# Input loading by quarters with two semaphores per ring slot, paced issue of the loads on the sync queue, and a single statistics shuffle for every pair

A Trainium2 kernel in raw Bass, reviewed for correctness before it was run.

## The reference

~~~python
import numpy as np
import jax
import jax.numpy as jnp
def _softmax(x, axis=-1):
    return jax.nn.softmax(x, axis=axis)
def _gelu(x):
    return jax.nn.gelu(x, approximate=True)
def _silu(x):
    return jax.nn.silu(x)
def _sigmoid(x):
    return jax.nn.sigmoid(x)
def _layernorm(x, axis=-1, eps=1e-05):
    m = jnp.mean(x, axis=axis, keepdims=True)
    v = jnp.var(x, axis=axis, keepdims=True)
    return (x - m) / jnp.sqrt(v + eps)
def _scatter_add(tgt, idx, src, axis=0):
    return tgt.at[idx].add(src)
def _segment_sum(src, seg, n):
    return jax.ops.segment_sum(src, seg, n)
kernel_name = 'mk_conv_preact_d1_conv_nchw256_r4_735293'
def setup_inputs(seed: int=0):
    np.random.seed(seed)
    _w = jnp.asarray
    def _rec_inputs():
        import jax
        import jax.numpy as jnp
        _gk = jax.random.key(seed)
        x = -0.0002091 + 1 * jax.random.normal(jax.random.fold_in(_gk, 1), (32, 64, 56, 56), jnp.float32)
        return x
    x = _rec_inputs()
    def _L0_conv_setup():
        import jax, jax.numpy as jnp
        import numpy as np
        B, CIN, COUT, H, W, K, KH, KW = (32, 64, 64, 56, 56, 4, 3, 3)
        STRIDE, PAD = ((1, 1), [(1, 1), (1, 1)])
        key = jax.random.key(seed)
        ks = jax.random.split(key, 8)
        s_w = 1.0 / np.sqrt(CIN * KH * KW)
        return {'x': jax.random.normal(ks[0], (B, CIN, H, W), jnp.float32), 'weight': jax.random.normal(ks[1], (K, COUT, CIN, KH, KW), jnp.float32) * s_w, 'bias': jax.random.normal(ks[2], (K, COUT), jnp.float32) * s_w, 'fc1_w': jax.random.normal(ks[3], (K, CIN), jnp.float32) / np.sqrt(CIN), 'fc1_b': jax.random.normal(ks[4], (K,), jnp.float32) * 0.01, 'fc2_w': jax.random.normal(ks[5], (K, K), jnp.float32) / np.sqrt(K), 'fc2_b': jax.random.normal(ks[6], (K,), jnp.float32) * 0.01}
    _L0_conv_all = _L0_conv_setup()
    _L0_conv_in = {k: v for k, v in _L0_conv_all.items() if k in ('weight', 'bias', 'fc1_w', 'fc1_b', 'fc2_w', 'fc2_b')}
    del _L0_conv_all
    return {'x': x, 'L0_conv_weight': _L0_conv_in['weight'], 'L0_conv_bias': _L0_conv_in['bias'], 'L0_conv_fc1_w': _L0_conv_in['fc1_w'], 'L0_conv_fc1_b': _L0_conv_in['fc1_b'], 'L0_conv_fc2_w': _L0_conv_in['fc2_w'], 'L0_conv_fc2_b': _L0_conv_in['fc2_b']}
def reference(x, L0_conv_weight, L0_conv_bias, L0_conv_fc1_w, L0_conv_fc1_b, L0_conv_fc2_w, L0_conv_fc2_b):
    import jax
    import jax.numpy as jnp
    def _L0_conv_ref(x, weight, bias, fc1_w, fc1_b, fc2_w, fc2_b):
        import jax, jax.numpy as jnp
        import numpy as np
        B, CIN, COUT, H, W, K, KH, KW = (32, 64, 64, 56, 56, 4, 3, 3)
        STRIDE, PAD = ((1, 1), [(1, 1), (1, 1)])
        pooled = x.mean(axis=(2, 3))
        a = jax.nn.relu(jnp.einsum('bc,kc->bk', pooled, fc1_w) + fc1_b)
        att = jax.nn.softmax(jnp.einsum('bk,jk->bj', a, fc2_w) + fc2_b, axis=1)
        agg_w = jnp.einsum('bk,koihw->boihw', att, weight)
        agg_b = att @ bias
        def conv_one(xi, wi):
            return jax.lax.conv_general_dilated(xi[None], wi, window_strides=STRIDE, padding=PAD, dimension_numbers=('NCHW', 'OIHW', 'NCHW'))[0]
        out = jax.vmap(conv_one)(x, agg_w)
        return out + agg_b[:, :, None, None]
    def _gn(v, G=32, eps=1e-05):
        B_, C_, H_, W_ = v.shape
        g = v.reshape(B_, G, C_ // G, H_, W_)
        m = jnp.mean(g, axis=(2, 3, 4), keepdims=True)
        s = jnp.var(g, axis=(2, 3, 4), keepdims=True)
        return ((g - m) / jnp.sqrt(s + eps)).reshape(v.shape)
    def _ln_c(v, eps=1e-06):
        m = jnp.mean(v, axis=1, keepdims=True)
        s = jnp.var(v, axis=1, keepdims=True)
        return (v - m) / jnp.sqrt(s + eps)
    def _ln_t(v, eps=1e-05):
        m = jnp.mean(v, axis=-1, keepdims=True)
        s = jnp.var(v, axis=-1, keepdims=True)
        return (v - m) / jnp.sqrt(s + eps)
    def _to_tokens(v):
        B_, C_, H_, W_ = v.shape
        return v.reshape(B_, C_, H_ * W_).transpose(0, 2, 1)
    def _from_tokens(t, like):
        B_, C_, H_, W_ = like.shape
        return t.transpose(0, 2, 1).reshape(B_, C_, H_, W_)
    x = x + _L0_conv_ref(_gn(x), L0_conv_weight, L0_conv_bias, L0_conv_fc1_w, L0_conv_fc1_b, L0_conv_fc2_w, L0_conv_fc2_b)
    return x
_drawn_inputs = setup_inputs
def setup_inputs(seed=0):
    import zlib
    import numpy as np
    out = dict(_drawn_inputs(seed))
    spreads = {}
    factors = {'L0_conv_bias': 3.014,
     'L0_conv_fc1_w': 8.0,
     'L0_conv_fc1_b': 8.0,
     'L0_conv_fc2_w': 8.0,
     'L0_conv_fc2_b': 8.0}
    for name, (base, spread) in spreads.items():
        noise = np.random.default_rng([zlib.crc32(name.encode()), seed]).standard_normal(out[name].shape)
        drawn = base * np.exp(spread * noise) if base else spread * noise
        out[name] = jnp.asarray(drawn.astype(out[name].dtype))
    for name, factor in factors.items():
        out[name] = (out[name] * factor).astype(out[name].dtype)
    return out
~~~

## The kernel before

This version passed the check below.

Parts that the change does not touch are left out, as marked.

~~~python
import concourse.bass as bass
from concourse import mybir
from concourse.alu_op_type import AluOpType as ALU
from contextlib import ExitStack
B, C, H, W, K, TAPS = 32, 64, 56, 56, 4, 9
PAIRS = B // 2
P = 2 * C
PIX = H * W
CENTRE = 4
REGION = H // 2
ROWS = 7
GROUPS = REGION // ROWS
GN = ROWS * W
HALF = REGION * W
SLOTS = 3
SPLIT = HALF + 2 * GN + W
LAST_ROWS = (8, 8, 7, 5)
TAP_ORDERS = ((4, 3, 5, 0, 1, 2, 6, 7, 8), (4, 3, 5, 6, 7, 8, 0, 1, 2))
CHUNK = 448
CHUNKS = PIX // CHUNK
PIECES = ((0, 2), (2, 4), (4, 6), (6, 7))
PIECE_OF = (0, 0, 1, 1, 2, 2, 3)
GATE = 1
XSCALE = 512.0
WLIMIT = 32768.0
EPS = 1e-5
ROOT_BITS = float(0x5F3759DF)
DOWN = 2.0 ** -40
FC1, BIAS, B1, FC2 = 0, K, 2 * K, 3 * K
SMALL = FC2 + K * (K + 1)
ONE, RANGE, WEIGHTS = K, K + 1, K + 2
SUMS = K + 2
TURNED = (2, 3, 0, 1)
X_RING = 4
WARM_PRODUCTS = (38, 8, 10, 5, 5, 4, 3)
EARLY = 4
GROUPED = 8
SUMS_AT = ((1, 2, 6), (1, 2, 2), (1, 2, 2), (1, 1, 8), (1, 0, 8), (1, 0, 1), (0, 2, 6), (0, 2, 4), (1, 0, 2))
SUMS_LATER = (1, 0, TAPS)
LED = 7
PART_ORDER = ((0, 0), (0, 1), (1, 0), (1, 1), (0, 2), (1, 2), (2, 0), (2, 1), (2, 2))
PARTS = tuple(slice(3 * row * C, 3 * (row + 1) * C) for row in (1, 0, 2))
def band(p, g, r):
    rows = LAST_ROWS if p == PAIRS - 1 else GROUPS * (ROWS,)
    at = sum(rows[:g])
    if r == 0:
        row = rows[-1] + at if g < GROUPS - 1 else 0
    else:
        row = REGION + at
    return row, rows[g], at * W
def mixed(p):
    return len(PARTS) * min(p + 1, EARLY) + (1 + p + 1 - EARLY if p >= EARLY else 0)
def mixtures(p):
    return len(PARTS) * min(p + 1, EARLY) + max(0, p + 1 - EARLY)
def shares(p, n=0):
    return n * K - max(0, n - 2) if p == 0 else K * (mixtures(p - 1) + n) - 1
def lows(p):
    return p + len(PARTS)
def dynamic_conv(nc, x, w_t, small, out):
    fp32, fp16 = mybir.dt.float32, mybir.dt.float16
    ACT, AX = mybir.ActivationFunctionType, mybir.AxisListType
    x_d = x.rearrange("(p i) c h w -> p (i c) (h w)", i=2)
    out_d = out.rearrange("(p i) c h w -> p (i c) (h w)", i=2)
    ctx = ExitStack()
    with ctx:
        def sb(name, shape, dt=fp32):
            return ctx.enter_context(nc.sbuf_tensor(name, shape, dt))
        def ps(name):
            return ctx.enter_context(nc.psum_tensor(name, [P, 512], fp32))
        def sem(name):
            return ctx.enter_context(nc.semaphore(name))
        x_sb = [sb(f"x{i}", [P, PIX]) for i in range(X_RING)]
        xh = [sb(f"xh{i}", [P, PIX], fp16) for i in range(2)]
        xl = [sb(f"xl{i}", [P, PIX], fp16) for i in range(2)]
        o_sb = [[sb(f"o{i}{r}", [P, HALF]) for r in range(2)] for i in range(2)]
        w_sb = sb("w_sb", [P, K, TAPS * C])
        mix = sb("mix", [P, TAPS * C])
# ... lines 78 to 87 left out
        wnorms = sb("wnorms", [P, 1])
        wbound = sb("wbound", [P, 1])
        stats = sb("stats", [P, 2, CHUNKS * 6])
        own = sb("own", [P, 2])
        mv = sb("mv", [P, 2])
        guess = sb("guess", [P, 1])
        vhalf = sb("vhalf", [P, 1])
        square = sb("square", [P, 1])
        part_guess = sb("part_guess", [P, 1])
        series = sb("series", [P, 1])
        diff = sb("diff", [P, 1])
        newton = sb("newton", [P, 1])
        better = sb("better", [P, 1])
        rstd = sb("rstd", [P, 1])
        fdiff = sb("fdiff", [P, K])
        sums = sb("sums", [P, SUMS])
        prod = sb("prod", [P, K, K + 1])
        logit = sb("logit", [P, K])
        nmax = sb("nmax", [P, 1])
        ex = sb("ex", [P, K])
        exsum = sb("exsum", [P, 1])
        stdx = sb("stdx", [P, 1])
        rsum = sb("rsum", [P, 1])
        wrange = sb("wrange", [P, 1])
        bprod = sb("bprod", [P, K])
        bsum = sb("bsum", [P, 1])
        gm = [sb(f"gm{i}", [P, 1]) for i in range(2)]
        std = [sb(f"std{i}", [P, 1]) for i in range(2)]
        xsc = [sb(f"xsc{i}", [P, 1]) for i in range(2)]
        xof = [sb(f"xof{i}", [P, 1]) for i in range(2)]
        wsc = [sb(f"wsc{i}", [P, 1]) for i in range(2)]
        par = [sb(f"par{i}", [P, 2]) for i in range(2)]
        crossed = [sb(f"crossed{i}", [P, 2]) for i in range(2)]
        acc = [[ps(f"acc{t}{r}") for r in range(2)] for t in range(SLOTS)]
        tiny = [ps(f"tiny{m}") for m in range(2)]
        s_small = sem("s_small")
        s_weights = [sem(f"s_weights{n}") for n in range(2)]
        s_range = sem("s_range")
        s_std = sem("s_std")
        s_rstd = sem("s_rstd")
        s_const = sem("s_const")
        s_warm = sem("s_warm")
        s_wsquares = sem("s_wsquares")
        s_wnorms = sem("s_wnorms")
        x_piece = [sem(f"x_piece{n}") for n in range(len(PIECES))]
        x_in = [sem(f"x_in{i}") for i in range(X_RING)]
        dch = sem("dch")
        gch = sem("gch")
        s_chunk = sem("s_chunk")
        s_eps = sem("s_eps")
        s_most = sem("s_most")
        s_stats = sem("s_stats")
        s_other = sem("s_other")
        s_sums = sem("s_sums")
        s_norm = sem("s_norm")
        s_fc1 = sem("s_fc1")
        s_bound = sem("s_bound")
        s_logit = sem("s_logit")
        s_wsc = sem("s_wsc")
        s_exp = sem("s_exp")
        s_part = sem("s_part")
        s_share = sem("s_share")
        s_bias = sem("s_bias")
        s_mix = sem("s_mix")
        s_wh = sem("s_wh")
        s_wl = sem("s_wl")
        s_xn = [sem(f"s_xn{half}") for half in range(2)]
        s_xh = [sem(f"s_xh{half}") for half in range(2)]
        s_quarter = [sem(f"s_quarter{n}") for n in range(4)]
        s_strip = sem("s_strip")
        s_scaled = sem("s_scaled")
        s_xl = [sem(f"s_xl{half}") for half in range(2)]
        s_xl_first = sem("s_xl_first")
        s_par = sem("s_par")
        s_outp = [sem(f"s_outp{i}") for i in range(2)]
        s_conv = sem("s_conv")
        s_res = sem("s_res")
        s_res_last = sem("s_res_last")
        stored = [[sem(f"stored{i}{r}") for r in range(2)] for i in range(2)]
        def rows_of(t, half):
            return t[:, half * HALF:(half + 1) * HALF]
        halves = (slice(0, C), slice(C, P))
        last_pair = PAIRS - 1
        def high_inputs_made(engine, p, half):
            if p < EARLY:
                for n in (2 * half, 2 * half + 1):
                    engine.wait_ge(s_quarter[n], p + 1)
            else:
                engine.wait_ge(s_xh[half], p - EARLY + 1)
        def upper_rows(p, g):
            row, rows, at = band(p, g, 0)
            return out_d[p][:, row * W:(row + rows) * W], o_sb[p % 2][0][:, at:at + rows * W]
        def lower_rows(p, m, g):
            row, rows, at = band(p, g, 1)
            return out_d[p][halves[m], row * W:(row + rows) * W], o_sb[p % 2][1][halves[1 - m], at:at + rows * W]
        block = ctx.enter_context(nc.Block())
        @block.sync
        def _(sp):
            def first_load(p, half):
                pixels = slice(half * HALF, (half + 1) * HALF)
                sp.dma_start(x_sb[p][:, pixels], x_d[p, :, pixels]).then_inc(x_in[p], 16)
            def load_quarter(p, n):
                for half in range(2):
                    sp.wait_ge(s_xl[half], p - X_RING + 1)
                pixels = slice(n * HALF // 2, (n + 1) * HALF // 2)
                sp.dma_start(x_sb[p % X_RING][:, pixels], x_d[p, :, pixels]).then_inc(x_in[p % X_RING], 16)
            def cross_params(p):
                i = p % 2
                sp.wait_ge(s_par, p + 1)
                for m in range(2):
                    sp.dma_start(crossed[i][halves[1 - m], :], par[i][halves[m], :]).then_inc(s_outp[i], 16)
            def store_group(p, g):
                i, n = p % 2, GROUPS * p + g
                sp.wait_ge(s_res, 2 * n + 1)
                sp.dma_start(*upper_rows(p, g)).then_inc(stored[i][0], 16)
                sp.wait_ge(s_res, 2 * n + 2)
                for m in range(2):
                    sp.dma_start(*lower_rows(p, m, g)).then_inc(stored[i][1], 16)
            for n, (first, end) in enumerate(PIECES):
                pixels = slice(first * CHUNK, end * CHUNK)
                sp.dma_start(x_sb[0][:, pixels], x_d[0, :, pixels]).then_inc(x_piece[n], 16)
            sp.wait_ge(x_piece[GATE], 16)
            for n, ks in enumerate((slice(0, 2), slice(2, K))):
                sp.dma_start(w_sb[:, ks, :], w_t[:, ks, :]).then_inc(s_weights[n], 16)
            sp.wait_ge(s_weights[0], 16)
            for p in range(1, X_RING):
                for half in range(2):
                    first_load(p, half)
            cross_params(0)
            for p in range(PAIRS):
                for g in range(GROUPS if p < last_pair else GROUPS - 1):
                    store_group(p, g)
                    if g == 2 and p < last_pair:
                        cross_params(p + 1)
                    if p + X_RING < PAIRS:
                        load_quarter(p + X_RING, g)
            i, g = last_pair % 2, GROUPS - 1
            sp.wait_ge(s_res, 2 * GROUPS * PAIRS - 1)
            sp.dma_start(*upper_rows(last_pair, g)).then_inc(stored[i][0], 16)
            sp.wait_ge(s_res_last, 1)
            sp.dma_start(*lower_rows(last_pair, 0, g)).then_inc(stored[i][1], 16)
            for i in range(2):
                for r in range(2):
                    sp.wait_ge(stored[i][r], 16 * (1 + r) * GROUPS * PAIRS // 2)
        @block.gpsimd
        def _(pool):
            nc.gpsimd.memset(ones[:], 1.0)
            nc.gpsimd.memset(half_power[:], 0.5)
            nc.gpsimd.memset(scale[:], 1.0 / DOWN / WLIMIT)
            nc.gpsimd.memset(sums[:], 1.0 / C)
            nc.gpsimd.memset(eye[:], 0.0).then_inc(s_const, 1)
            pool.wait_ge(s_const, 1)
            nc.gpsimd.affine_select(out=eye[:], in_=eye[:], compare_op=ALU.not_equal, fill=1.0, base=0,
                                    pattern=[[-1, C]], channel_multiplier=1).then_inc(s_const, 1)
            pool.wait_ge(s_const, 2)
            nc.gpsimd.affine_select(out=eye[:], in_=eye[:], compare_op=ALU.not_equal, fill=1.0, base=-C,
                                    pattern=[[-1, C]], channel_multiplier=1).then_inc(s_const, 1)
            pool.wait_ge(s_small, 16)
            nc.gpsimd.tensor_scalar(b1_part[:], small_sb[:, B1:B1 + K], 1.0 / C, None,
                                    ALU.mult).then_inc(s_const, 1)
            pool.wait_ge(s_const, 4)
            def second_low_inputs(p):
                pool.wait_ge(s_xn[1], p + 1)
                high_inputs_made(pool, p, 1)
                pool.wait_ge(s_xl[0], p + 1)
                if p >= 2:
                    pool.wait_ge(s_conv, 2 * GROUPS * (p - 1))
                i = p % 2
                for start, end, done in ((HALF, SPLIT, s_xl_first), (SPLIT, PIX, s_xl[1])):
                    nc.gpsimd.tensor_tensor(xl[i][:, start:end], x_sb[p][:, start:end], xh[i][:, start:end],
                                            ALU.subtract).then_inc(done, 1)
            pool.wait_ge(s_wsquares, 1)
            nc.gpsimd.tensor_tensor(wnorms[:], wsquares[:], half_power[:], ALU.pow).then_inc(s_wnorms, 1)
            for p in range(EARLY):
                second_low_inputs(p)
        @block.vector
        def _(dve):
            LINKS = 5
            def link(n, ins):
                ins.then_inc(dch, 1)
                dve.wait_ge(dch, n)
            swap = [n ^ 1 for n in range(32)]
            def swap_stats(p, first, end):
                columns = slice(6 * first, 6 * end)
                return nc.vector.stream_shuffle(stats[:, 1, columns], stats[:, 0, columns], swap)
            def chunk_stats(p, start=0, end=CHUNKS):
                for t in range(start, end):
                    if p == 0:
                        dve.wait_ge(x_piece[PIECE_OF[t]], 16)
                    elif t == start:
                        dve.wait_ge(x_in[p % X_RING], 64 * (p // X_RING) + 32 * (p % X_RING != 0))
                    if p >= 1 and t == 0:
                        dve.wait_ge(s_norm, p)
                    if p == 0 and t == CHUNKS - 1:
                        dve.wait_ge(s_most, 1)
                        dve.wait_ge(s_eps, 1)
                        swap_stats(0, 0, CHUNKS - 1).then_inc(s_other, 1)
                    ins = nc.vector.bn_stats(stats[:, 0, 6 * t:6 * t + 6], x_sb[p % X_RING][:, t * CHUNK:(t + 1) * CHUNK])
                    if t == 0:
                        ins.then_inc(s_chunk, 1)
                    elif t == 2:
                        dve.wait_ge(s_chunk, p + 1)
                        nc.vector.tensor_scalar(stats[:, 0, 2:3], stats[:, 0, 2:3], EPS * PIX, None,
                                                ALU.add).then_inc(s_eps, 1)
                    elif p == 0 and t == CHUNKS - 2:
                        ins.then_inc(s_most, 1)
                if end == CHUNKS:
                    ins.then_inc(s_stats, 1)
            def swap_last_stats(p):
                dve.wait_ge(s_stats, p + 1)
                if p >= 1:
                    dve.wait_ge(s_eps, p + 1)
                swap_stats(p, CHUNKS - 1 if p == 0 else 0, CHUNKS).then_inc(s_other, 1)
            def group_stats(p):
                tt, ts, stt = nc.vector.tensor_tensor, nc.vector.tensor_scalar, nc.vector.scalar_tensor_tensor
                n, i = 8 * p, p % 2
                def glink(n, ins):
                    ins.then_inc(gch, 1)
                    dve.wait_ge(gch, n)
                nc.vector.bn_aggr(own[:], stats[:, 0, :]).then_inc(gch, 1)
                dve.wait_ge(s_other, p + 2)
                glink(n + 2, nc.vector.bn_aggr(mv[:], stats[:].rearrange("p a b -> p (a b)")))
                var = mv[:, 1:2]
                ts(guess[:].bitcast(mybir.dt.int32), var.bitcast(mybir.dt.int32), -0.5, ROOT_BITS, ALU.mult,
                   ALU.add).then_inc(gch, 1)
                ts(vhalf[:], var, -0.5, None, ALU.mult)
                tt(diff[:], own[:, 0:1], mv[:, 0:1], ALU.subtract).then_inc(gch, 1)
                dve.wait_ge(gch, n + 4)
                stt(out=square[:], in0=guess[:], scalar=guess[:], in1=var, op0=ALU.mult, op1=ALU.mult).then_inc(gch, 1)
                ts(part_guess[:], guess[:], 0.375, None, ALU.mult)
                dve.wait_ge(gch, n + 5)
                stt(out=series[:], in0=square[:], scalar=-10.0 / 3.0, in1=square[:], op0=ALU.add,
                    op1=ALU.mult).then_inc(gch, 1)
                if p >= 2:
                    for half in range(2):
                        dve.wait_ge(s_xn[half], p - 1)
                ts(gm[i][:], mv[:, 0:1], 1.0, None, ALU.mult)
                dve.wait_ge(gch, n + 6)
                stt(out=better[:], in0=series[:], scalar=5.0, in1=part_guess[:], op0=ALU.add,
                    op1=ALU.mult).then_inc(gch, 1)
                if p == 0:
                    dve.wait_ge(s_const, 4)
                    dve.wait_ge(s_small, 16)
                ts(fdiff[:], small_sb[:, FC1:FC1 + K], diff[:], None, ALU.mult)
                dve.wait_ge(gch, n + 7)
                glink(n + 8, stt(out=newton[:], in0=better[:], scalar=better[:], in1=vhalf[:], op0=ALU.mult, op1=ALU.mult))
                stt(out=rstd[:], in0=newton[:], scalar=1.5, in1=better[:], op0=ALU.add, op1=ALU.mult).then_inc(s_rstd, 1)
                dve.wait_ge(s_rstd, p + 1)
                if p >= 1:
                    dve.wait_ge(s_fc1, 2 * p)
                deviation = dict(in0=var, scalar=1.0 / WLIMIT, in1=rstd[:], op0=ALU.mult, op1=ALU.mult)
                if p >= 1:
                    stt(out=std[i][:], **deviation).then_inc(s_std, 1)
                stt(out=sums[:, 0:K], in0=fdiff[:], scalar=rstd[:], in1=b1_part[:], op0=ALU.mult, op1=ALU.add)
                if p == 0:
                    stt(out=sums[:, RANGE:RANGE + 1], **deviation).then_inc(s_sums, 1)
                else:
                    dve.wait_ge(s_std, p)
                    dve.wait_ge(s_bound, 1)
                    tt(sums[:, RANGE:RANGE + 1], std[i][:], wbound[:], ALU.add).then_inc(s_sums, 1)
                ts(xsc[i][:], rstd[:], XSCALE, None, ALU.mult)
                ts(xof[i][:], mv[:, 0:1], -XSCALE, rstd[:], ALU.mult, ALU.mult).then_inc(s_norm, 1)
                if p == 0:
                    stt(out=std[0][:], **deviation)
                if 1 <= p < PAIRS - 1:
                    chunk_stats(p + 1, 0, 1)
            def logits(p):
# ... lines 355 to 362 left out
            def scale_step(p, k):
                n, i = LINKS * p, p % 2
                if k == 0:
                    nc.vector.tensor_reduce(exsum[:], ex[:], AX.X, ALU.add).then_inc(dch, 1)
                elif k == 1:
                    dve.wait_ge(dch, n + 3)
                    nc.vector.scalar_tensor_tensor(out=stdx[:], in0=std[i][:], scalar=WLIMIT, in1=exsum[:],
                                                   op0=ALU.mult, op1=ALU.mult).then_inc(dch, 1)
                    total = tiny[i][:, RANGE:RANGE + 1]
                    if p == 0:
                        dve.wait_ge(s_range, 1)
                        nc.vector.scalar_tensor_tensor(
                            out=wrange[:], in0=tiny[1][:, WEIGHTS:WEIGHTS + 1], scalar=total, in1=exsum[:],
                            op0=ALU.add, op1=ALU.mult).then_inc(dch, 1)
                    else:
                        nc.vector.tensor_scalar(wrange[:], total, exsum[:], None, ALU.mult).then_inc(dch, 1)
                elif k == 2:
                    dve.wait_ge(dch, n + 5)
                    nc.vector.reciprocal(wsc[i][:], wrange[:]).then_inc(s_wsc, 1)
            def share(p, k, part, done):
                columns = dict(out=mix[:, part], in0=w_sb[:, k, part])
                if done > shares(p):
                    dve.wait_ge(s_part, done)
                if k == 0:
                    ins = nc.vector.tensor_scalar(**columns, scalar1=ex[:, 0:1], scalar2=None, op0=ALU.mult)
                else:
                    ins = nc.vector.scalar_tensor_tensor(**columns, scalar=ex[:, k:k + 1], in1=mix[:, part],
                                                         op0=ALU.mult, op1=ALU.add)
                ins.then_inc(s_part, 1)
            def add_residual():
                centre = mix[:, CENTRE * C:(CENTRE + 1) * C]
                nc.vector.scalar_tensor_tensor(out=centre, in0=eye[:], scalar=stdx[:], in1=centre,
                                               op0=ALU.mult, op1=ALU.add).then_inc(s_mix, 1)
            def mixture(p):
# ... lines 397 to 399 left out
                for k in range(K):
                    share(p, k, slice(0, TAPS * C), done + k)
                    scale_step(p, k)
                    params_step(p, k)
                dve.wait_ge(s_part, done + K)
                add_residual()
            def last_quarter(p):
                i = p % 2
                dve.wait_ge(s_norm, p + 1)
                if p >= 2:
                    dve.wait_ge(s_conv, 2 * GROUPS * (p - 1))
                pixels = slice(3 * HALF // 2, PIX)
                nc.vector.tensor_scalar(xh[i][:, pixels], x_sb[p][:, pixels], xsc[i][:], xof[i][:], ALU.mult,
                                        ALU.add).then_inc(s_quarter[3], 1)
            def first_mixture():
# ... lines 415 to 439 left out
            def mixture_in_parts(p):
                dve.wait_ge(s_exp, p + 1)
                dve.wait_ge(s_wh, mixed(p - 1))
                for n, part in enumerate(PARTS):
# ... lines 444 to 446 left out
                    for k in range(K):
                        share(p, k, part, done + k)
                        if n == 0:
                            scale_step(p, k)
                        elif n == 1:
                            params_step(p, k)
                    if n == 0:
# ... lines 454 to 471 left out
            def low_inputs(p, half):
# ... lines 473 to 475 left out
                if p >= 2:
                    dve.wait_ge(s_conv, 2 * GROUPS * (p - 1))
                nc.vector.tensor_tensor(rows_of(xl[i], half), rows_of(x_sb[p % X_RING], half),
                                        rows_of(xh[i], half), ALU.subtract).then_inc(s_xl[half], 1)
            def normalise(p, half):
                high_inputs_made(dve, p, half)
                i = p % 2
                v = rows_of(x_sb[p % X_RING], half)
                nc.vector.tensor_scalar(v, v, xsc[i][:], xof[i][:], ALU.mult, ALU.add).then_inc(s_xn[half], 1)
            def params_step(p, k):
                n, i = LINKS * p, p % 2
                if k == 0:
# ... lines 488 to 490 left out
                    if p == 0:
                        nc.vector.tensor_scalar(par[0][:, 0:1], tiny[1][:, WEIGHTS:WEIGHTS + 1], total, 1.0 / XSCALE,
                                                ALU.add, ALU.mult)
                    else:
                        nc.vector.tensor_scalar(par[i][:, 0:1], total, 1.0 / XSCALE, None, ALU.mult)
                    nc.vector.tensor_tensor(bprod[:], ex[:], small_sb[:, BIAS:BIAS + K], ALU.mult).then_inc(s_bias, 1)
                elif k == 1:
                    nc.vector.reciprocal(rsum[:], exsum[:])
                    dve.wait_ge(s_bias, 2 * p + 1)
                    nc.vector.tensor_reduce(bsum[:], bprod[:], AX.X, ALU.add).then_inc(s_bias, 1)
                elif k == 2:
                    dve.wait_ge(s_bias, 2 * p + 2)
                    nc.vector.tensor_scalar(par[i][:, 1:2], bsum[:], rsum[:], gm[i][:], ALU.mult,
                                            ALU.add).then_inc(s_par, 1)
            def normalise_first_quarter():
                dve.wait_ge(s_quarter[0], 1)
                v = x_sb[0][:, 0:HALF // 2]
                nc.vector.tensor_scalar(v, v, xsc[0][:], xof[0][:], ALU.mult, ALU.add).then_inc(s_scaled, 1)
            nc.vector.memset(warm[:], 0.0).then_inc(s_warm, 1)
# ... lines 510 to 517 left out
            low_inputs(0, 0)
            chunk_stats(1, 1, CHUNKS)
            swap_last_stats(1)
            group_stats(1)
            for p in range(1, EARLY):
# ... lines 523 to 526 left out
                low_inputs(p, 0)
                chunk_stats(p + 1, 1, CHUNKS)
                swap_last_stats(p + 1)
                group_stats(p + 1)
            for p in range(EARLY, PAIRS):
                logits(p)
                if p + 1 < PAIRS:
                    chunk_stats(p + 1, 1, 2)
                mixture(p)
                if p + 1 < PAIRS:
                    chunk_stats(p + 1, 2, 5)
                low_weights(p)
                if p <= LED:
                    normalise(p, 0)
                if p + 1 < PAIRS:
                    chunk_stats(p + 1, 5, CHUNKS)
                low_inputs(p, 0)
                low_inputs(p, 1)
                if p + 1 < PAIRS:
                    swap_last_stats(p + 1)
                    group_stats(p + 1)
            i, n = last_pair % 2, GROUPS * PAIRS - 1
            dve.wait_ge(s_outp[i], 32 * (last_pair // 2 + 1))
            dve.wait_ge(s_conv, 2 * n + 2)
            _, rows, at = band(last_pair, GROUPS - 1, 1)
            nc.vector.tensor_scalar(o_sb[i][1][:, at:HALF], acc[n % SLOTS][1][:, 0:rows * W], crossed[i][:, 0:1],
                                    crossed[i][:, 1:2], ALU.mult, ALU.add).then_inc(s_res_last, 1)
        @block.scalar
        def _(act):
            def normalise(p, half):
                i = p % 2
                act.wait_ge(s_xh[half], p - EARLY + 1)
                v = rows_of(x_sb[p % X_RING], half)
                nc.scalar.activation(v, v, ACT.Identity, bias=xof[i][:], scale=xsc[i][:]).then_inc(s_xn[half], 1)
            def normalise_quarter(p, n):
                i = p % 2
                act.wait_ge(s_quarter[n], p + 1)
                v = x_sb[p][:, n * HALF // 2:(n + 1) * HALF // 2]
                ins = nc.scalar.activation(v, v, ACT.Identity, bias=xof[i][:], scale=xsc[i][:])
                if n % 2 == 1:
                    ins.then_inc(s_xn[n // 2], 1)
            def high_quarter(p, n):
                i = p % 2
                act.wait_ge(s_norm, p + 1)
                if p >= 2:
                    act.wait_ge(s_conv, 2 * GROUPS * (p - 1))
                pixels = slice(n * HALF // 2, (n + 1) * HALF // 2)
                nc.scalar.activation(xh[i][:, pixels], x_sb[p][:, pixels], ACT.Identity,
                                     bias=xof[i][:], scale=xsc[i][:]).then_inc(s_quarter[n], 1)
            def first_high(first, end, done):
                act.wait_ge(s_norm, 1)
                pixels = slice(first * GN, end * GN)
                nc.scalar.activation(xh[0][:, pixels], x_sb[0][:, pixels], ACT.Identity,
                                     bias=xof[0][:], scale=xsc[0][:]).then_inc(done, 1)
            def high_from_x(p, half):
                i = p % 2
                act.wait_ge(s_norm, p + 1)
                if p >= 2:
                    act.wait_ge(s_conv, 2 * GROUPS * (p - 1))
                nc.scalar.activation(rows_of(xh[i], half), rows_of(x_sb[p % X_RING], half), ACT.Identity,
                                     bias=xof[i][:], scale=xsc[i][:]).then_inc(s_xh[half], 1)
            def high_weights(p):
# ... lines 589 to 593 left out
                high, mixed_w = (t.rearrange("p (r n) -> p r n", r=3) for t in (wh[i], mix))
                for rows in (slice(1, 2), slice(0, 3, 2)) if p == EARLY else (slice(0, 3),):
                    nc.scalar.activation(high[:, rows], mixed_w[:, rows], ACT.Copy, scale=wsc[i][:]).then_inc(s_wh, 1)
            def high_weights_part(p, n):
                i = p % 2
                if n == 0:
# ... lines 600 to 603 left out
                    if p >= 2:
                        act.wait_ge(s_conv, 2 * GROUPS * (p - 1))
                else:
                    act.wait_ge(s_part, shares(p, n + 1))
                part = PARTS[n]
# ... lines 609 to 620 left out
            def results(p, g, regions=range(2)):
                i, n = p % 2, GROUPS * p + g
                for r in regions:
                    if g == 0:
                        if r == 0:
                            act.wait_ge(s_par, p + 1)
                        else:
                            act.wait_ge(s_outp[i], 32 * (p // 2 + 1))
                        if p == 0:
# ... lines 630 to 679 left out
            normalise(4, 1)
            for p in range(4, PAIRS):
                if p > LED:
                    results(p - 1, 3)
                if p + 1 < PAIRS:
                    if p < LED:
                        high_from_x(p + 1, 0)
# ... lines 687 to 693 left out
                        normalise(p + 1, 1)
                    else:
                        high_from_x(p + 1, 0)
                        exponentials(p + 1)
# ... lines 698 to 703 left out
                        results(p, 2)
                else:
                    for g in range(GROUPS - 1):
                        results(p, g)
# ... lines 708 to 711 left out
        def _(pe):
# ... lines 713 to 727 left out
            def products(p, g, weights, inputs, steps=range(TAPS), start=False, stop=False):
                i, n = p % 2, GROUPS * p + g
                for step in steps:
                    for r in range(2):
                        for m in range(2):
                            tap = TAP_ORDERS[r if g == GROUPS - 1 else 0][step]
                            kh, kw = tap // 3, tap % 3
                            row, rows, _ = band(p, g, r)
                            r0 = row + kh - 1
                            top, bottom = max(0, -r0), min(rows, H - r0)
                            left, right = max(0, 1 - kw), min(W, W + 1 - kw)
                            pixels = acc[n % SLOTS][r][halves[m ^ r], 0:rows * W].rearrange("p (r c) -> p r c", c=W)
                            window = inputs[i].rearrange("p (r c) -> p r c", c=W)[
                                halves[m], r0 + top:r0 + bottom, left + kw - 1:right + kw - 1]
                            ins = nc.tensor.matmul(pixels[:, top:bottom, left:right],
                                                   weights[i][halves[m], tap * C:(tap + 1) * C], window,
                                                   start=start and step == 0, stop=stop and step == TAPS - 1)
                        if stop and step == TAPS - 1:
                            ins.then_inc(s_conv, 1)
            def high(p, g, steps=range(TAPS)):
                products(p, g, wh, xh, steps, start=True)
            def low(p, g, kind):
                weights, inputs = (wl, wh)[kind], (xh, xl)[kind]
                at = SUMS_AT[p] if p < len(SUMS_AT) else SUMS_LATER
                if at[:2] == (kind, g) and p + 1 < PAIRS:
                    products(p, g, weights, inputs, range(at[2]), stop=kind == 1)
                    image_sums(p + 1)
                    products(p, g, weights, inputs, range(at[2], TAPS), stop=kind == 1)
                else:
                    products(p, g, weights, inputs, stop=kind == 1)
            def slot_free(p, g):
# ... lines 759 to 775 left out
            for n in range(len(PARTS)):
                steps = range(3 * n, 3 * n + 3)
                pe.wait_ge(s_wh, n + 1)
                for g in range(SLOTS):
                    if (n, g) == (0, 0):
                        pe.wait_ge(s_strip, 2)
                    elif (n, g) == (0, 1):
                        pe.wait_ge(s_quarter[1], 1)
                        pe.wait_ge(s_quarter[2], 1)
                    elif (n, g) == (0, 2):
                        pe.wait_ge(s_quarter[3], 1)
                    elif (n, g) == (1, 0):
                        pe.wait_ge(s_quarter[0], 1)
                    high(0, g, steps)
                pe.wait_ge(s_wl, n + 1)
                for g in range(SLOTS):
                    products(0, g, wl, xh, steps)
            for p in range(GROUPED):
                for n, g in PART_ORDER if 1 <= p < EARLY else ():
                    if n == 0:
                        slot_free(p, g)
                    if g == 0:
                        pe.wait_ge(s_wh, mixed(p - 1) + n + 1)
                    if (n, g) == (0, 0):
                        pe.wait_ge(s_quarter[0], p + 1)
                        pe.wait_ge(s_quarter[2], p + 1)
                    elif (n, g) == (0, 1):
                        pe.wait_ge(s_quarter[1], p + 1)
                    elif (n, g) == (0, 2):
# ... lines 805 to 818 left out
                if p >= 1:
                    pe.wait_ge(s_wl, lows(p))
                    for g in range(SLOTS):
                        low(p, g, 0)
                pe.wait_ge(s_xl[0], p + 1)
                pe.wait_ge(*((s_xl_first, p + 1) if p < EARLY else (s_xl[1], p + 1)))
                for g in range(SLOTS):
                    if g == 2:
                        pe.wait_ge(s_xl[1], p + 1)
                    low(p, g, 1)
                g = GROUPS - 1
# ... lines 830 to 837 left out
            for first in range(0, GROUPS, 2):
# ... lines 839 to 843 left out
                for g in (first, first + 1):
                    for half in range(2):
                        pe.wait_ge(s_xl[half], p + 1)
                    low(p, g, 1)
            for p in range(GROUPED + 1, PAIRS):
# ... lines 849 to 851 left out
                for g in range(GROUPS):
# ... lines 853 to 857 left out
                    if g == 0:
                        for half in range(2):
                            pe.wait_ge(s_xl[half], p + 1)
                    low(p, g, 1)
def kernel(x, L0_conv_weight, L0_conv_bias, L0_conv_fc1_w, L0_conv_fc1_b, L0_conv_fc2_w, L0_conv_fc2_b):
# ... lines 863 to 870 left out
    arrays = {
        "x": np.ascontiguousarray(x),
        "w_t": np.concatenate([w, w[:, turned]], axis=0),
        "small": np.ascontiguousarray(np.concatenate([
            np.tile(np.asarray(L0_conv_fc1_w).T, (2, 1)),
            np.concatenate([bias, bias[:, turned]], axis=0),
            np.tile(np.asarray(L0_conv_fc1_b)[None], (P, 1)),
            np.concatenate([np.tile(rows.reshape(1, K * (K + 1)), (C, 1)) for rows in (fc2, fc2[turned])], axis=0),
# ... lines 879 to 881 left out
    ins = [nc.dram_tensor(n, a.shape, mybir.dt.from_np(a.dtype), kind="ExternalInput").ap()
           for n, a in arrays.items()]
    out = nc.dram_tensor("out", (B, C, H, W), mybir.dt.float32, kind="ExternalOutput").ap()
# ... lines 885 to 888 left out
~~~

## The change

Input pairs 1 to 15 are now all loaded in quarters. Each ring slot has one semaphore for even quarters and one for odd quarters, so the sync engine can hold a quarter back until the one two places earlier has landed. This keeps few input loads in flight at the start and during the first eight pairs, which leaves DMA capacity to the weights, the parameter crossings and the stores. Pair 0 also drops its split partner shuffle and uses the same single `stream_shuffle` as later pairs, which removes `s_most`.

~~~diff
--- before.py
+++ after.py
@@ -129,14 +129,13 @@
         s_warm = sem("s_warm")
         s_wsquares = sem("s_wsquares")
         s_wnorms = sem("s_wnorms")
         x_piece = [sem(f"x_piece{n}") for n in range(len(PIECES))]
-        x_in = [sem(f"x_in{i}") for i in range(X_RING)]
+        x_in = [[sem(f"x_in{i}{n}") for n in range(2)] for i in range(X_RING)]
         dch = sem("dch")
         gch = sem("gch")
         s_chunk = sem("s_chunk")
         s_eps = sem("s_eps")
-        s_most = sem("s_most")
         s_stats = sem("s_stats")
         s_other = sem("s_other")
         s_sums = sem("s_sums")
         s_norm = sem("s_norm")
@@ -182,16 +181,16 @@
             return out_d[p][halves[m], row * W:(row + rows) * W], o_sb[p % 2][1][halves[1 - m], at:at + rows * W]
         block = ctx.enter_context(nc.Block())
         @block.sync
         def _(sp):
-            def first_load(p, half):
-                pixels = slice(half * HALF, (half + 1) * HALF)
-                sp.dma_start(x_sb[p][:, pixels], x_d[p, :, pixels]).then_inc(x_in[p], 16)
             def load_quarter(p, n):
-                for half in range(2):
-                    sp.wait_ge(s_xl[half], p - X_RING + 1)
+                if p >= X_RING:
+                    for half in range(2):
+                        sp.wait_ge(s_xl[half], p - X_RING + 1)
                 pixels = slice(n * HALF // 2, (n + 1) * HALF // 2)
-                sp.dma_start(x_sb[p % X_RING][:, pixels], x_d[p, :, pixels]).then_inc(x_in[p % X_RING], 16)
+                sp.dma_start(x_sb[p % X_RING][:, pixels], x_d[p, :, pixels]).then_inc(x_in[p % X_RING][n % 2], 16)
+            def quarter_landed(p, n):
+                sp.wait_ge(x_in[p % X_RING][n % 2], 32 * (p // X_RING - (p % X_RING == 0)) + 16 * (n // 2 + 1))
             def cross_params(p):
                 i = p % 2
                 sp.wait_ge(s_par, p + 1)
                 for m in range(2):
@@ -209,19 +208,30 @@
             sp.wait_ge(x_piece[GATE], 16)
             for n, ks in enumerate((slice(0, 2), slice(2, K))):
                 sp.dma_start(w_sb[:, ks, :], w_t[:, ks, :]).then_inc(s_weights[n], 16)
             sp.wait_ge(s_weights[0], 16)
-            for p in range(1, X_RING):
-                for half in range(2):
-                    first_load(p, half)
+            for n in range(4):
+                load_quarter(1, n)
             cross_params(0)
+            for p in range(2, X_RING):
+                for n in range(4):
+                    if n >= 2:
+                        quarter_landed(p, n - 2)
+                    else:
+                        quarter_landed(p - 1, n + 2)
+                    load_quarter(p, n)
             for p in range(PAIRS):
                 for g in range(GROUPS if p < last_pair else GROUPS - 1):
                     store_group(p, g)
                     if g == 2 and p < last_pair:
                         cross_params(p + 1)
-                    if p + X_RING < PAIRS:
-                        load_quarter(p + X_RING, g)
+                    if p + X_RING < PAIRS and (p >= GROUPED or g == 2):
+                        load_quarter(p + X_RING, 0 if p < GROUPED else g)
+                if p < GROUPED:
+                    for n in range(1, 4):
+                        if n >= 2:
+                            quarter_landed(p + X_RING, n - 2)
+                        load_quarter(p + X_RING, n)
             i, g = last_pair % 2, GROUPS - 1
             sp.wait_ge(s_res, 2 * GROUPS * PAIRS - 1)
             sp.dma_start(*upper_rows(last_pair, g)).then_inc(stored[i][0], 16)
             sp.wait_ge(s_res_last, 1)
@@ -266,47 +276,38 @@
             def link(n, ins):
                 ins.then_inc(dch, 1)
                 dve.wait_ge(dch, n)
             swap = [n ^ 1 for n in range(32)]
-            def swap_stats(p, first, end):
-                columns = slice(6 * first, 6 * end)
-                return nc.vector.stream_shuffle(stats[:, 1, columns], stats[:, 0, columns], swap)
             def chunk_stats(p, start=0, end=CHUNKS):
                 for t in range(start, end):
                     if p == 0:
                         dve.wait_ge(x_piece[PIECE_OF[t]], 16)
                     elif t == start:
-                        dve.wait_ge(x_in[p % X_RING], 64 * (p // X_RING) + 32 * (p % X_RING != 0))
+                        for n in range(2):
+                            dve.wait_ge(x_in[p % X_RING][n], 32 * (p // X_RING + (p % X_RING != 0)))
                     if p >= 1 and t == 0:
                         dve.wait_ge(s_norm, p)
-                    if p == 0 and t == CHUNKS - 1:
-                        dve.wait_ge(s_most, 1)
-                        dve.wait_ge(s_eps, 1)
-                        swap_stats(0, 0, CHUNKS - 1).then_inc(s_other, 1)
                     ins = nc.vector.bn_stats(stats[:, 0, 6 * t:6 * t + 6], x_sb[p % X_RING][:, t * CHUNK:(t + 1) * CHUNK])
                     if t == 0:
                         ins.then_inc(s_chunk, 1)
                     elif t == 2:
                         dve.wait_ge(s_chunk, p + 1)
                         nc.vector.tensor_scalar(stats[:, 0, 2:3], stats[:, 0, 2:3], EPS * PIX, None,
                                                 ALU.add).then_inc(s_eps, 1)
-                    elif p == 0 and t == CHUNKS - 2:
-                        ins.then_inc(s_most, 1)
                 if end == CHUNKS:
                     ins.then_inc(s_stats, 1)
             def swap_last_stats(p):
                 dve.wait_ge(s_stats, p + 1)
-                if p >= 1:
-                    dve.wait_ge(s_eps, p + 1)
-                swap_stats(p, CHUNKS - 1 if p == 0 else 0, CHUNKS).then_inc(s_other, 1)
+                dve.wait_ge(s_eps, p + 1)
+                nc.vector.stream_shuffle(stats[:, 1, :], stats[:, 0, :], swap).then_inc(s_other, 1)
             def group_stats(p):
                 tt, ts, stt = nc.vector.tensor_tensor, nc.vector.tensor_scalar, nc.vector.scalar_tensor_tensor
                 n, i = 8 * p, p % 2
                 def glink(n, ins):
                     ins.then_inc(gch, 1)
                     dve.wait_ge(gch, n)
                 nc.vector.bn_aggr(own[:], stats[:, 0, :]).then_inc(gch, 1)
-                dve.wait_ge(s_other, p + 2)
+                dve.wait_ge(s_other, p + 1)
                 glink(n + 2, nc.vector.bn_aggr(mv[:], stats[:].rearrange("p a b -> p (a b)")))
                 var = mv[:, 1:2]
                 ts(guess[:].bitcast(mybir.dt.int32), var.bitcast(mybir.dt.int32), -0.5, ROOT_BITS, ALU.mult,
                    ALU.add).then_inc(gch, 1)
~~~

## The check

The check is the build for the chip, then a run in the instruction-level simulator with its race detector on. The run must end, and the outputs must be finite and agree with the reference within bounds. The ways it can end:

A. it passes
B. a data race: two accesses to the same memory (SBUF, PSUM or DRAM) that nothing orders, a PSUM bank conflict among them
C. a semaphore race: a wait that different increments can meet, or an increment or clear that is not ordered with a wait and can change what the wait sees
D. deadlock or hang: instructions wait on each other for ever, whether the build finds the cycle, the simulator stops, or the run times out
E. NaN or inf turns up in an output or on the way
F. wrong values: finite, but they differ from the reference by more than the check allows
G. a read of memory that was never written or still holds another tile's data, or an access out of bounds
H. the build refuses the kernel: no space, an operand or instruction that the hardware rules do not allow, or a check of the builder such as low-precision accumulation
I. the chip stops the program with an error

## The review, before the run

**`x_in` counts.** Each pair adds 32 to each parity semaphore of its slot. Slot 0 skips pair 0, which uses `x_piece`.
- The vector wait is `32 * (p // X_RING + (p % X_RING != 0))`. Pair 1 gives 32, pair 4 gives 32, pair 5 gives 64, pair 12 gives 96 (pairs 4, 8, 12) and pair 13 gives 128. All are exact.
- `quarter_landed(p, n)` gives 16 and 32 for pair 2, 16 for pair 4, 48 for pair 8 (32 from pair 4) and 80 for pair 9 (64 from pairs 1 and 5). All are exact.

**Ambiguous waits.** A partial wait is dangerous if quarters n and n+2 are in flight together on one semaphore.
- Pair 1 issues all four quarters freely, but its waits are only for 32 on each parity, so both quarters are required.
- For pairs 2 and 3, the wait for 16 comes before the same queue issues quarter n+2.
- For pairs 4 to 11, quarter 0 goes out at `g == 2` and quarter 1 after the group loop. Quarters 2 and 3 each follow `quarter_landed(p + X_RING, n - 2)`.
- Pairs 12 to 15 have two quarters in flight per semaphore, but only the vector engine waits, at the full multiple of 32.

**Increments left from the previous tenant of a slot.** Pair 3's quarters 2 and 3 are never awaited by the sync engine directly. Pair 7's loads, however, wait `s_xl[half]` at 4. That follows the vector waits of `chunk_stats(3)`, so those increments are over.

**Coverage.** For p below 8 the quarters are 0 at `g == 2`, then 1, 2 and 3. For p from 8 to 11 they are g = 0 to 3. Every pair from 1 to 15 is loaded exactly once.

**Overwriting `x_sb`.** The `s_xl` guard is skipped only for p below 4, where the slots are fresh. For later pairs it is unchanged, and the loads for p below 8 move later. Pool's first slice signals `s_xl_first`, which the sync engine does not await. Quarter 2 now follows `store_group(p, 3)`, which depends on products that awaited it, so its ordering is no weaker than before.

**Deadlock.** This is the place that deserves the least trust, because loads now sit behind `cross_params(0)` and behind stores.
- `cross_params(0)` needs `s_par` at 1. Pair 0's parameters must be computed before `exponentials(1)`, which follows `logits(1)`, overwrites `ex`. The visible vector code from `low_inputs(0, 0)` to `group_stats(1)` contains no parameter step, so they come earlier still. The first need for pair 2 is the `chunk_stats(2, 0, 1)` at the end of `group_stats(1)`. Pair 1 is issued before the crossing, so there is no cycle.
- Pair p+4 now waits for `store_group(p, 3)` and `cross_params(p + 1)`. Group 3 of pair p needs `image_sums(p + 1)`, hence pair p+1's input. The crossing needs the mixture of p+1, which follows the first chunk of p+2. Pair p+2 was issued at sync trip p-2.
- The scalar engine puts `results(7, 3)` at the start of trip 8. Pair 11 is first needed at the end of `group_stats(10)`, in vector trip 9. The slack is enough.
- `quarter_landed` waits only on DMAs already issued, so it always ends.

**Statistics.** `s_other` now rises once per pair and the wait is `p + 1`, which matches. `swap_last_stats` awaits `s_stats` and `s_eps` at `p + 1`, so pair 0 follows the ordering that already passed for later pairs. The shuffle covers all 42 columns, so the second row is fully written before `bn_aggr(mv)`. The mathematics is unchanged.

**Build.** Visible code has no leftover use of `s_most`, `swap_stats` or `first_load`, and every visible `x_in` use has two indices. The net cost is three semaphores, for a visible total of about 64. A stale use in unseen lines is the remaining build risk.

Chances: A 0.91, B 0.02, C 0.02, D 0.03, E 0.00, F 0.01, G 0.00, H 0.01, I 0.00.

Forecast: A

## The result

The version passed the check. It also gave the right result on a Trainium2 chip.

## An earlier try

An earlier version of this change failed with a semaphore race:

~~~text
SemaphoreRace: SP (I-68) waits for semaphore $115 x_in1 >= 48, which can be met by SP (I-60) (incremented it to 16), SP (I-61) (incremented it to 32), SP (I-62) (incremented it to 48) and also by SP (I-61) (incremented it to 32), SP (I-62) (incremented it to 48), SP (I-63) (incremented it to 64): on hardware the wait may pass after either.
~~~

From that version to this one:

~~~diff
--- before.py
+++ after.py
@@ -124,19 +124,19 @@
         s_weights = [sem(f"s_weights{n}") for n in range(2)]
         s_range = sem("s_range")
         s_std = sem("s_std")
         s_rstd = sem("s_rstd")
         s_const = sem("s_const")
         s_warm = sem("s_warm")
         s_wsquares = sem("s_wsquares")
         s_wnorms = sem("s_wnorms")
         x_piece = [sem(f"x_piece{n}") for n in range(len(PIECES))]
-        x_in = [sem(f"x_in{i}") for i in range(X_RING)]
+        x_in = [[sem(f"x_in{i}{n}") for n in range(2)] for i in range(X_RING)]
         dch = sem("dch")
         gch = sem("gch")
         s_chunk = sem("s_chunk")
         s_eps = sem("s_eps")
         s_stats = sem("s_stats")
         s_other = sem("s_other")
         s_sums = sem("s_sums")
         s_norm = sem("s_norm")
         s_fc1 = sem("s_fc1")
@@ -181,21 +181,21 @@
             return out_d[p][halves[m], row * W:(row + rows) * W], o_sb[p % 2][1][halves[1 - m], at:at + rows * W]
         block = ctx.enter_context(nc.Block())
         @block.sync
         def _(sp):
             def load_quarter(p, n):
                 if p >= X_RING:
                     for half in range(2):
                         sp.wait_ge(s_xl[half], p - X_RING + 1)
                 pixels = slice(n * HALF // 2, (n + 1) * HALF // 2)
-                sp.dma_start(x_sb[p % X_RING][:, pixels], x_d[p, :, pixels]).then_inc(x_in[p % X_RING], 16)
+                sp.dma_start(x_sb[p % X_RING][:, pixels], x_d[p, :, pixels]).then_inc(x_in[p % X_RING][n % 2], 16)
             def quarter_landed(p, n):
-                sp.wait_ge(x_in[p % X_RING], 64 * (p // X_RING - (p % X_RING == 0)) + 16 * (n + 1))
+                sp.wait_ge(x_in[p % X_RING][n % 2], 32 * (p // X_RING - (p % X_RING == 0)) + 16 * (n // 2 + 1))
             def cross_params(p):
                 i = p % 2
                 sp.wait_ge(s_par, p + 1)
                 for m in range(2):
                     sp.dma_start(crossed[i][halves[1 - m], :], par[i][halves[m], :]).then_inc(s_outp[i], 16)
             def store_group(p, g):
                 i, n = p % 2, GROUPS * p + g
                 sp.wait_ge(s_res, 2 * n + 1)
                 sp.dma_start(*upper_rows(p, g)).then_inc(stored[i][0], 16)
@@ -276,19 +276,20 @@
             def link(n, ins):
                 ins.then_inc(dch, 1)
                 dve.wait_ge(dch, n)
             swap = [n ^ 1 for n in range(32)]
             def chunk_stats(p, start=0, end=CHUNKS):
                 for t in range(start, end):
                     if p == 0:
                         dve.wait_ge(x_piece[PIECE_OF[t]], 16)
                     elif t == start:
-                        dve.wait_ge(x_in[p % X_RING], 64 * (p // X_RING + (p % X_RING != 0)))
+                        for n in range(2):
+                            dve.wait_ge(x_in[p % X_RING][n], 32 * (p // X_RING + (p % X_RING != 0)))
                     if p >= 1 and t == 0:
                         dve.wait_ge(s_norm, p)
                     ins = nc.vector.bn_stats(stats[:, 0, 6 * t:6 * t + 6], x_sb[p % X_RING][:, t * CHUNK:(t + 1) * CHUNK])
                     if t == 0:
                         ins.then_inc(s_chunk, 1)
                     elif t == 2:
                         dve.wait_ge(s_chunk, p + 1)
                         nc.vector.tensor_scalar(stats[:, 0, 2:3], stats[:, 0, 2:3], EPS * PIX, None,
                                                 ALU.add).then_inc(s_eps, 1)
~~~

## Why

**Telling the quarters apart.** The earlier try used one semaphore per ring slot, with the wait value `64 * (p // X_RING - (p % X_RING == 0)) + 16 * (n + 1)`. The race report names I-60 to I-63, which take x_in1 to 16, 32, 48 and 64. Only pair 1's four loads start slot 1 from zero, so these are `load_quarter(1, 0)` to `load_quarter(1, 3)`, issued with no wait between them. The wait for 48 is `quarter_landed(1, 2)`, made before pair 2's first quarter. Any three of the four loads add up to 48, so the wait does not mean that quarter 2 has landed.

Now each load increments `x_in[p % X_RING][n % 2]`. For pair 1, `quarter_landed(1, 2)` waits for 32 on the even semaphore, where only quarters 0 and 2 count. Both must have landed.

Parity alone is not enough; the issue order does the rest. For pair 2, quarter 2 goes out only after `quarter_landed(p, n - 2)` has seen 16. While that wait is pending, quarter 0 is the pair's only load on the even semaphore. Quarter 1 may be in flight, but it counts on the odd one. Under the earlier single semaphore, this wait for 16 could have been met by quarter 0 or quarter 1, so it would also have been ambiguous. Only one report is shown.

Pairs 4 to 11 follow the same rule: quarter 0 goes out at `g == 2`, quarter 1 after the group loop, and quarters 2 and 3 each after their wait.

**A reused slot.** For pair 5, the wait is 32 from pair 1 plus 16. Pair 1's increments are over by then, because `load_quarter` waits on both `s_xl` semaphores, and those follow the vector engine's full wait for the pair. With a base off by one tenant, the wait would pass at once or ask for increments not yet issued.

**Pairs 12 to 15.** These are issued without `quarter_landed`, so two loads can share a semaphore in flight. That is sound because only the vector engine waits, for `32 * (p // X_RING + (p % X_RING != 0))`, which needs every load so far. A wait at +16 there, with both loads in flight, would bring the race back (not run).

**The statistics.** `s_other` now rises once per pair, and the wait became `p + 1`. Had `p + 2` stayed, `group_stats(0)` would wait for 2 when only `swap_last_stats(0)` had run. The next increment lies later on the same vector queue, so the kernel would hang (not run). `swap_last_stats` now waits for `s_eps` for pair 0 too, as the dropped first shuffle did, so the single shuffle cannot read column 2 before the epsilon is added.

**Progress.** Pairs 2 and 3 now load after `cross_params(0)`, and pairs 4 to 11 load their last three quarters after `store_group(p, 3)` of the pair four places earlier. The first visible need for pair 2 is `chunk_stats(p + 1, 0, 1)` at the end of `group_stats(1)`. Pair 11 is first needed at the end of `group_stats(10)`, while its last quarters follow the store of pair 7's group 3. The passing run shows that no cycle closes.

**Not settled.** Some of the scalar, vector and tensor code is left out, so the progress argument is partly an inference that the pass supports. The earlier ambiguous wait looks harmless to the data, because the sync engine only paced itself by it and the vector engine waited for the full count; no run shows that. Whether the pacing makes the kernel faster is not shown.

## On a chip

The version gave the right result on a Trainium2 chip, so nothing about its values is left open for that run. The page "DMA: Bandwidth & Descriptors" of the Trainium skill says that loads in flight together complete in no fixed order. One right run therefore does not try every order; that safety rests on the waits in the code and on the race detector.

## The review in hindsight

The forecast was right. The deciding step was "A partial wait is dangerous if quarters n and n+2 are in flight together on one semaphore", followed by a walk through pairs 1, 2 to 3, 4 to 11 and 12 to 15.

The earlier try failed in the first of those places, pair 1 with all four quarters in flight. The review closed it with the right reason: "its waits are only for 32 on each parity, so both quarters are required." It also saw that pairs 12 to 15 are safe because only a full-count wait looks at them.

It gave the largest single share of its doubt to deadlock, 0.03 of 0.09. That was reasonable, since loads had moved behind a crossing and behind stores, and its ordering of the first need for pairs 2 and 11 is consistent with the pass. The step for `s_other`, "now rises once per pair and the wait is `p + 1`", was correct.

## What to carry to other kernels

When one transfer is cut into several that are waited for one by one, check each partial wait: list every DMA that may be in flight on that semaphore, and ask whether a different subset can reach the value. Alternating two semaphores does not settle this by itself: for each wait, check that the next load on the same semaphore is held until the previous one has been awaited, or that the wait counts every load that may be in flight on it. When a semaphore's number of increments per trip changes, work out its wait value again for the first trip.
